# A change to a kernel

A Trainium2 kernel in raw Bass. Each change is traced through the code before it is run; then its result is given, and at the end why.

## The inputs

The reference program's inputs, by name, type and shape:

~~~text
x: float32 [16, 112, 112, 96]
L0_conv_qkv_w: float32 [96, 288]
L0_conv_qkv_b: float32 [288]
L0_conv_proj_w: float32 [96, 96]
L0_conv_proj_b: float32 [96]
L0_conv_rel_bias: float32 [169, 3]
L0_conv_ln1_g: float32 [96]
L0_conv_ln1_b: float32 [96]
L0_conv_ln2_g: float32 [96]
L0_conv_ln2_b: float32 [96]
L0_conv_fc1_w: float32 [96, 384]
L0_conv_fc1_b: float32 [384]
L0_conv_fc2_w: float32 [384, 96]
L0_conv_fc2_b: float32 [96]
L1_conv_dw_kernel: float32 [3, 3, 1, 96]
L1_conv_dw_bias: float32 [96]
L1_conv_pw_kernel: float32 [1, 1, 96, 96]
L1_conv_pw_bias: float32 [96]
L1_conv_gamma: float32 [96]
L1_conv_beta: float32 [96]
L1_conv_moving_mean: float32 [96]
L1_conv_moving_var: float32 [96]
~~~

## The kernel

This version passes the check below. Parts that the changes do not touch are left out, as marked.

~~~python
from contextlib import ExitStack
import numpy as np
import concourse.bass as bass
from concourse import mybir
ALU = mybir.AluOpType
ACT = mybir.ActivationFunctionType
F32 = mybir.dt.float32
AX_X = mybir.AxisListType.X
WS, SHIFT = 7, 3
NT = WS * WS
HW, C, HEADS = 112, 96, 3
HD = C // HEADS
NWIN = HW // WS
TOK = WS * HW
PT_ = WS * NWIN
HALF = TOK // 2
HID = 4 * C
# ... lines 18 to 25 stand in the diff
MASKED = -100.0
MAP_W = HW + 2
AREA = 10
AREAS = 5
TOP_ROWS, LOW_ROWS = 5, 2
# ... lines 31 to 37 stand in the diff
                     moving_mean, moving_var, eye, rolled_eye, mask, head_blocks, out):
    B = x.shape[0]
    NS = B * NWIN
    LOOPS = (NS - 3 - LOOP_FIRST) // UNROLL
    x_chunks = x.rearrange("b h (c j) f -> (b h c) (j f)", j=WS)
    out_rows = out.rearrange("b h w f -> (b h) w f")
    def nth(strip, tiles, tile):
        if isinstance(strip, int) and strip > NS - 1:
            return tiles * NS
        return tiles * strip + tile + 1
    def wait(eng, sem, count):
        if isinstance(count, int) and count <= 0:
            return
        eng.wait_ge(sem, count)
    def has(strip):
        return not isinstance(strip, int) or 0 <= strip < NS
# ... lines 54 to 58 left out
    def steps(eng, step, first=-2):
# ... lines 60 to 68 left out
    def area_of_strip(s):
        k = s % NWIN
        own = k % 2 + (k + 1) // NWIN + is_zero(s % (2 * NWIN), 2 * NWIN) * 3 \
            + is_zero((s + NWIN) % (2 * NWIN), 2 * NWIN) * 4
        return own * AREA
    def area_below_strip(s):
        k = (s + 1) % NWIN
        below = k % 2 + (k + 1) // NWIN + is_zero((s + 1) % (2 * NWIN), 2 * NWIN) * 4 \
            + is_zero((s + 1 + NWIN) % (2 * NWIN), 2 * NWIN) * 3
        return below * AREA
    with ExitStack() as ctx:
        def sb(name, *shape):
            return ctx.enter_context(nc.sbuf_tensor(name, list(shape), F32))
        def sem(name):
# ... lines 83 to 91 stand in the diff
        wpw = sb("wpw", C + 1, C)
        taps = sb("taps", C, 9)
        cols = sb("cols", C, 8)
        bqkv = sb("bqkv", C, 3)
        bfc1 = sb("bfc1", 128, MC)
        minus_half = sb("minus_half", 128, WS)
        table_load = sb("table_load", 1, 2)
        x_in = sb("x_in", PT_, 4, WS, C)
        xn = sb("xn", PT_, WS, C)
        x1 = sb("x1", PT_, WS, C)
        x1n = sb("x1n", PT_, WS, C)
        o_tile = sb("o_tile", HW, 2, WS, C)
# ... lines 104 to 121 stand in the diff
                ("offset", (WS,)))} for i in (1, 2)]
        bank = [ctx.enter_context(nc.psum_tensor(f"bank{i}", [128, 512], F32)) for i in range(8)]
        const_loaded, rows_loaded = sem("const_loaded"), sem("rows_loaded")
        bias_loaded, row_moved = sem("bias_loaded"), sem("row_moved")
        pool_cleared, dve_set, pe_set, pool_set = sem("pool_cleared"), sem("dve_set"), sem("pe_set"), sem("pool_set")
# ... lines 127 to 137 stand in the diff
        xn_ready, x1n_ready = sem("xn_ready"), sem("x1n_ready")
        s_biased, max_ready, sum_done, rec_ready = sem("s_biased"), sem("max_ready"), sem("sum_done"), sem("rec_ready")
        v_ready, y_ready, x1_ready = sem("v_ready"), sem("y_ready"), sem("x1_ready")
        stats_done = [sem("stats1_done"), sem("stats2_done")]
        parts_done = [sem("parts1_done"), sem("parts2_done")]
        halves_done = [sem("halves1_done"), sem("halves2_done")]
        ln_ready = [sem("ln1_ready"), sem("ln2_ready")]
        top_done, low_done = sem("top_done"), sem("low_done")
        shifted, p_ready = sem("shifted"), sem("p_ready")
        rstd_done = [sem("rstd1_done"), sem("rstd2_done")]
        scale_ready = [sem("scale1_ready"), sem("scale2_ready")]
        xn_rest, x1n_rest = sem("xn_rest"), sem("x1n_rest")
        bias0 = hT[:, 0, 0:HEADS * NT]
        maskt = hT[:, 1, 0:4 * NT].rearrange("p (a b m) -> p a b m", a=2, b=2)
        pw_raw = hT[0:C, 2, 0:C]
        qkv_raw = hT[0:C, 2, C:4 * C]
        proj_row = hT[0:1, 2, 4 * C:5 * C]
        w1_raw = x1T[:, 0:HID]
        rows = x1[0:1].rearrange("p j f -> p (j f)")
        proj_b_row, pw_b_row, beta_row, mean_row = (
            rows[:, i * C:(i + 1) * C] for i in range(4))
        scratch = x1n[0:1].rearrange("p j f -> p (j f)")
        row_a, row_b, pw_row = (scratch[:, i * C:(i + 1) * C] for i in range(3))
        ones, bn_diag = xn[0:C, 0], xn[0:C, 1]
        var_eps, inv_std, bn_factor = (xn[0:C, 2, i:i + 1] for i in range(3))
        block = ctx.enter_context(nc.Block())
# ... lines 164 to 170 stand in the diff
                (taps[:], dw_kernel),
                (bqkv[:], qkv_b),
                (bfc1[:], fc1_b),
            ] + [(cols[:, i:i + 1], v.rearrange("(f u) -> f u", u=1))
                 for i, v in enumerate((ln1_g, ln1_b, ln2_g, ln2_b, fc2_b, dw_bias, gamma, moving_var))]
            for dst, src in const:
                sp.dma_start(dst, src).then_inc(const_loaded, 16)
            for dst, src in ((proj_b_row, proj_b), (pw_b_row, pw_bias), (beta_row, beta),
                             (mean_row, moving_mean)):
                sp.dma_start(dst, src.rearrange("(u f) -> u f", u=1)).then_inc(rows_loaded, 16)
            def load(t, phase):
                s = t + 3
                if not has(s):
                    return
                slot = (phase + 3) % UNROLL
                wait(sp, x1_ready, nth(t - 1, 2, 1))
                image, k = s // NWIN, s % NWIN
                first = (image * HW + k * WS + SHIFT) * NWIN
                wrapped = (image * HW + (k + 1) % NWIN * WS) * NWIN
                top = (WS - SHIFT) * NWIN
# ... lines 191 to 204 stand in the diff
                    return
                slot = phase % 2
                wait(sp, out_ready, nth(i, 2, 1))
                image, k = i // NWIN, (i + 1) % NWIN
                top = image * HW + k * WS + 2
                low = image * HW + (k + 1) % NWIN * WS
                for row, at, n in ((top, 0, TOP_ROWS), (low, TOP_ROWS, LOW_ROWS)):
                    sp.dma_start(out_rows[bass.ds(start(row, B * HW - n), n)].rearrange("r w f -> w r f"),
# ... lines 213 to 219 stand in the diff
            sp.wait_ge(dve_set, 6)
            sp.dma_start(wproj[C:C + 1], proj_row).then_inc(row_moved, 16)
            sp.wait_ge(dve_set, 11)
            sp.dma_start(wpw[C:C + 1], pw_row).then_inc(row_moved, 16)
            sp.wait_ge(pool_cleared, 1)
            side = 2 * WS - 1
            for jx in range(WS):
                for ry in range(WS):
                    n = jx * WS + ry
                    src = rel_bias_rt[:, WS - 1 - jx:side - jx, WS - 1 - ry:side - ry]
                    sp.dma_start(bias0[n:n + 1], src).then_inc(bias_loaded, 16)
            sp.wait_ge(bias_loaded, 16 * NT)
            sp.dma_start(bias0[64:64 + NT], bias0[0:NT]).then_inc(bias_loaded, 16)
            sp.wait_ge(dve_cleared, 2)
            steps(sp, step, first=-1)
            stores = [(NS + 1) // 2, NS // 2]
            sp.wait_ge(out_stored[1], 32 * stores[0])
            sp.wait_ge(out_stored[0], 32 * stores[1])
# ... lines 238 to 244 stand in the diff
            for m in range(MC):
                pe.matmul(bank[1][:, m:m + 1], w1_raw[:, m * 128:(m + 1) * 128], cols[:, 3:4], start=True, stop=True)
            pe.matmul(bank[2][0:1, 0:C], cols[:, 5:6], pw_raw, start=True, stop=True).then_inc(pe_set, 1)
            pe.wait_ge(dve_set, 3)
            pe.matmul(bank[3][0:1, 0:C], bqkv[:, 2:3], wproj[0:C], start=True, stop=True).then_inc(pe_set, 1)
            pe.wait_ge(dve_set, 10)
            pe.matmul(bank[4][0:C, 0:C], ones, bn_diag, start=True, stop=True).then_inc(pe_set, 1)
            pe.wait_ge(dve_set, 12)
            pe.wait_ge(row_moved, 32)
            pe.wait_ge(pool_cleared, 2)
            pe.wait_ge(dve_cleared, 2)
            def scores(t):
# ... lines 257 to 307 stand in the diff
                for i, (js, b) in enumerate(((range(4, 7), 0), (range(0, 4), 7))):
                    if i == 0:
                        wait(pe, x1n_rest, nth(t - 1, 1, 0))
                        wait(pe, s_biased, nth(t, 3, 0))
# ... lines 312 to 314 left out
                    for a, j in enumerate(js):
                        mm = pe.transpose(bank[b][0:C, a * PT_:(a + 1) * PT_], x1n[:, j, :], ident[0:PT_, 0:PT_])
                    mm.then_inc(x1t_psum, 1)
            def hidden(t, half):
                if not has(t - 1):
                    return
                for i in range(MC * half, MC * (half + 1)):
# ... lines 322 to 325 left out
                    if i < 2:
                        wait(pe, k_copied, nth(t + 1, 2, i))
                    elif i == 2:
                        wait(pe, x1t_ready, nth(t - 1, 2, 1))
                    else:
                        wait(pe, h_ready, nth(t - 1, 6, i - 3))
                    pe.matmul(bank[5 + i % 3][:, 0:n * PT_], w1[:, m * 128:(m + 1) * 128],
                              x1T[:, first * PT_:(first + n) * PT_], start=True, stop=True).then_inc(h_psum, 1)
            def second_layer(t):
                if not has(t - 1):
                    return
                for half, (first, n) in enumerate(((0, 4), (4, 3))):
                    wait(pe, h_ready, nth(t - 1, 6, 3 * half + 2))
                    if half == 0:
                        wait(pe, x1t_ready, nth(t - 1, 2, 0))
                    else:
                        wait(pe, v_ready, nth(t + 1, 2, 0))
                        wait(pe, s_biased, nth(t, 3, 1))
                    for a in range(n):
                        j = first + a
                        for m in range(MC):
                            mm = pe.matmul(bank[half][0:PT_, a * C:(a + 1) * C], hT[:, m, j * PT_:(j + 1) * PT_],
# ... lines 348 to 385 stand in the diff
                    return
                wait(pe, xn_ready, nth(t + 2, 1, 0))
                wait(pe, xn_rest, nth(t + 2, 1, 0))
                js, perm, b = ((range(3, 7), ident[0:PT_, 0:PT_], 7), (range(0, 3), roll[:], 0))[i]
                if i == 0:
                    wait(pe, h_ready, nth(t - 1, 6, 5))
                else:
                    wait(pe, y_ready, nth(t - 1, 2, 0))
                for a, j in enumerate(js):
                    mm = pe.transpose(bank[b][0:C, a * PT_:(a + 1) * PT_], xn[:, j, :], perm)
                mm.then_inc(xt_psum, 1)
            def pointwise(t, phase):
                if not has(t - 4):
# ... lines 399 to 401 left out
                for i, ((first, n), b) in enumerate(zip(HALVES, (3, 4))):
                    wait(pe, q_ready, nth(t + 1, 2, i))
                    wait(pe, ymap_ready, nth(t - 2, 2, 1))
                    wait(pe, out_ready, nth(t - 5, 2, i))
                    for a in range(n):
                        mm = pe.matmul(bank[b][0:HW, a * C:(a + 1) * C], acc[:, phase % 2, first + a, :], wpw[:],
                                       start=True, stop=True)
                    mm.then_inc(pw_psum, 1)
# ... lines 410 to 420 stand in the diff
                    mm.then_inc(yt_psum, 1)
# ... lines 422 to 428 stand in the diff
                    for a in range(n):
                        j = first + a
                        col = j - SHIFT if j >= SHIFT else j - SHIFT + WS
                        mm = pe.matmul(bank[b][0:PT_, a * C:(a + 1) * C],
                                       attnT[:, col * WS:(col + 1) * WS, :], wproj[:],
                                       start=True, stop=True)
                    mm.then_inc(proj_psum, 1)
# ... lines 436 to 458 stand in the diff
        @block.scalar
        def _(act):
            act.wait_ge(dve_set, 12)
            act.wait_ge(pool_cleared, 2)
            act.wait_ge(dve_cleared, 2)
# ... lines 464 to 477 stand in the diff
                                   bias=bqkv[:, 0:1], scale=SCALE).then_inc(q_ready, 1)
# ... lines 479 to 486 stand in the diff
            def outputs(t, phase):
                if not has(t - 4):
                    return
                slot = phase % 2
                wait(act, out_stored[slot], 32 * ((t - 4) // 2))
                for i, ((first, n), b) in enumerate(zip(HALVES, (3, 4))):
                    wait(act, pw_psum, nth(t - 4, 2, i))
                    act.copy(o_tile[:, slot, first:first + n],
                             bank[b][0:HW, 0:n * C].rearrange("p (r f) -> p r f", r=n)).then_inc(out_ready, 1)
            def normalise(which, s, dst, src, ready):
                b = ln[which]
                wait(act, scale_ready[which], nth(s, 1, 0))
                for j in range(ACT_NORM):
                    last = act.activation(dst[:, j], src[:, j], ACT.Identity, bias=b["offset"][:, j:j + 1],
                                          scale=b["rstd"][:, j:j + 1])
                last.then_inc(ready, 1)
            def x1_turned(t):
                if not has(t - 1):
                    return
                wait(act, h_psum, nth(t - 2, 6, 5))
                for i, (first, n, b) in enumerate(((4, 3, 0), (0, 4, 7))):
                    wait(act, x1t_psum, nth(t - 1, 2, i))
                    act.copy(x1T[:, first * PT_:(first + n) * PT_], bank[b][0:C, 0:n * PT_]).then_inc(x1t_ready, 1)
            def gelus(t):
                if not has(t - 1):
# ... lines 512 to 514 left out
                for i in range(2 * MC):
                    half, m = i // MC, i % MC
                    first, n = ((0, 4), (4, 3))[half]
# ... lines 518 to 547 stand in the diff
                first, n, b = ((0, 4, 7), (4, 3, 0))[i]
                wait(act, v_psum, nth(t + 1, 2, 1))
                wait(act, xt_psum, nth(t + 2, 2, i))
                src = bank[b][0:C, 0:n * PT_].rearrange("p (n w) -> p n w", w=NWIN)
                dst = xT[:].rearrange("p (w n) -> p n w", w=NWIN)[:, first * WS:(first + n) * WS, :]
                act.copy(dst, src).then_inc(xt_ready, 1)
            def into_map(t, phase):
                if not has(t - 1):
# ... lines 556 to 559 left out
                area = area_of_strip(s)
                if phase == 0:
                    parts = [(0, 4, area + 2), (4, 3, area + 6 + (s % NWIN + 1) // NWIN)]
# ... lines 563 to 569 stand in the diff
                        dst = ymap[:, bass.ds(start(row, AREAS * AREA - nr), nr), 1:1 + HW].rearrange("p r (c j) -> p j r c", j=WS)
                        last = act.activation(dst[:, first:first + n], src[:, :, r0:r0 + nr, :], ACT.Relu,
                                              bias=cols[:, 4:5])
                    last.then_inc(ymap_ready, 1)
            def step(t, phase):
                queries(t)
                if has(t - 1):
# ... lines 577 to 582 left out
                for g in range(3):
                    exps(t, g)
                if has(t + 2):
# ... lines 586 to 594 stand in the diff
            steps(act, step)
        @block.vector
        def _(dve):
            dve.memset(attnT[C:C + 1], 1.0)
            dve.memset(acc[C:C + 1], 1.0)
            dve.memset(ones, 1.0).then_inc(dve_set, 1)
# ... lines 601 to 621 stand in the diff
            dve.tensor_scalar(var_eps, cols[:, 7:8], BN_EPS, None, ALU.add).then_inc(dve_set, 1)
            dve.wait_ge(pool_set, 1)
            dve.tensor_tensor(bn_factor, inv_std, cols[:, 6:7], ALU.mult).then_inc(dve_set, 1)
            dve.wait_ge(dve_set, 9)
            dve.tensor_scalar(bn_diag, ident[0:C, 0:C], bn_factor, None, ALU.mult).then_inc(dve_set, 1)
            dve.tensor_tensor(row_a, bank[2][0:1, 0:C], pw_b_row, ALU.add).then_inc(row_step, 1)
# ... lines 628 to 631 left out
            dve.tensor_tensor(row_a, row_b, bank[4][0:1, 0:C], ALU.mult).then_inc(row_step, 1)
            dve.wait_ge(row_step, 3)
            dve.tensor_tensor(pw_row, row_a, beta_row, ALU.add).then_inc(dve_set, 1)
            dve.tensor_tensor(wpw[0:C], bank[4][0:C, 0:C], pw_raw, ALU.mult).then_inc(dve_set, 1)
            dve.wait_ge(dve_set, 12)
            dve.wait_ge(dve_cleared, 2)
            dve.wait_ge(pool_cleared, 2)
# ... lines 639 to 684 stand in the diff
                c = t - 3
                if not has(c):
                    return
                dy, dx = i // 3 - 1, i % 3
                top = area_below_strip(c) + 1 + dy
                low = top + TOP_ROWS + ((c + 1) % NWIN + 1) // NWIN
                if i == 0:
                    wait(dve, ymap_ready, nth(c + 1, 2, 1))
                    wait(dve, pw_psum, nth(t - 5, 2, 1))
                for row, at, n, done in ((top, 0, TOP_ROWS, top_done), (low, TOP_ROWS, LOW_ROWS, low_done)):
                    src = ymap[:, bass.ds(start(row, AREAS * AREA - n), n), dx:dx + HW]
                    dst = acc[0:C, (phase + 1) % 2, at:at + n, :]
                    if i == 0:
                        dve.tensor_scalar(dst, src, taps[:, 0:1], None, ALU.mult).then_inc(done, 1)
                    else:
                        wait(dve, done, nth(c, 9, i - 1))
                        dve.scalar_tensor_tensor(out=dst, in0=src, scalar=taps[:, i:i + 1], in1=dst,
                                                 op0=ALU.mult, op1=ALU.add).then_inc(done, 1)
# ... lines 703 to 720 stand in the diff
                    last = dve.bn_stats(b["stats"][:, j], src[:, j])
                last.then_inc(stats_done[which], 1)
                st = b["stats"]
                wait(dve, stats_done[which], nth(s, 1, 0))
                dve.tensor_tensor(b["sum"][:], st[:, :, 1], st[:, :, 4], ALU.add)
                dve.tensor_tensor(b["diff"][:], st[:, :, 1], st[:, :, 4], ALU.subtract)
                dve.tensor_tensor(b["dev"][:], st[:, :, 2], st[:, :, 5], ALU.add).then_inc(parts_done[which], 1)
                wait(dve, parts_done[which], nth(s, 1, 0))
                dve.tensor_scalar(b["minus_mean"][:], b["sum"][:], -0.5, None, ALU.mult)
                dve.scalar_tensor_tensor(out=b["between"][:], in0=b["diff"][:], scalar=0.25, in1=b["diff"][:],
                                         op0=ALU.mult, op1=ALU.mult)
                dve.tensor_scalar(b["within"][:], b["dev"][:], 1.0 / C, eps, ALU.mult, ALU.add)\
                    .then_inc(halves_done[which], 1)
                wait(dve, halves_done[which], nth(s, 1, 0))
                dve.tensor_tensor(b["var_eps"][:], b["between"][:], b["within"][:], ALU.add)\
                    .then_inc(ln_ready[which], 1)
            def norm_x(t, phase):
                if not has(t + 2):
                    return
                slot = (phase + 2) % UNROLL
                wait(dve, xn_ready, nth(t + 1, 1, 0))
                wait(dve, xn_rest, nth(t + 1, 1, 0))
                wait(dve, x_loaded[slot], 32 * ((t + 2) // UNROLL + 1))
                norm_stats(0, t + 2, x_in[:, slot], LN_EPS)
            def add_x1(t):
# ... lines 746 to 750 left out
                for i, (first, n) in enumerate(((0, 4), (4, 3))):
                    wait(dve, y_psum, nth(t - 1, 2, i))
                    js = slice(first, first + n)
                    dve.tensor_tensor(x1[:, js], bank[i][0:PT_, 0:n * C].rearrange("p (j f) -> p j f", j=n),
                                      x1[:, js], ALU.add).then_inc(y_ready, 1)
            def add_x(t, phase):
# ... lines 757 to 759 left out
                for i, (first, n, b) in enumerate(((0, 4, 5), (4, 3, 7))):
                    wait(dve, proj_psum, nth(t, 2, i))
                    js = slice(first, first + n)
                    dve.tensor_tensor(x1[:, js], bank[b][0:PT_, 0:n * C].rearrange("p (j f) -> p j f", j=n),
                                      x_in[:, phase, js], ALU.add).then_inc(x1_ready, 1)
# ... lines 765 to 789 left out
        def _(pool):
# ... lines 791 to 793 left out
            pool.memset(prob[:], 0.0).then_inc(pool_cleared, 1)
            pool.wait_ge(pool_cleared, 2)
            pool.wait_ge(dve_set, 8)
            pool.tensor_tensor(inv_std, var_eps, minus_half[0:C, 0:1], ALU.pow).then_inc(pool_set, 1)
# ... lines 798 to 815 stand in the diff
                wait(pool, ln_ready[which], nth(s, 1, 0))
                pool.tensor_tensor(b["rstd"][:], b["var_eps"][:], minus_half[0:PT_], ALU.pow)\
                    .then_inc(rstd_done[which], 1)
                wait(pool, rstd_done[which], nth(s, 1, 0))
                pool.tensor_tensor(b["offset"][:], b["minus_mean"][:], b["rstd"][:], ALU.mult)\
                    .then_inc(scale_ready[which], 1)
                for j in range(ACT_NORM, WS):
                    last = pool.tensor_scalar(dst[:, j], src[:, j], b["minus_mean"][:, j:j + 1],
                                              b["rstd"][:, j:j + 1], ALU.add, ALU.mult)
                last.then_inc(done, 1)
            def step(t, phase):
                if has(t - 1):
# ... lines 828 to 832 left out
                if has(t + 2):
# ... lines 834 to 838 left out
_F = "float32"
# ... lines 840 to 845 left out
def constants():
    eye = np.eye(128, dtype=_F)
# ... lines 848 to 851 left out
    col, row = np.arange(NT) // WS, np.arange(NT) % WS
# ... lines 853 to 855 left out
    mask = np.zeros((128, 2, 2, NT), _F)
    for last_strip in range(2):
        for last_pair in range(2):
# ... lines 859 to 863 left out
    first, second = slice(0, NT), slice(64, 64 + NT)
# ... lines 865 to 869 left out
def kernel(**inputs):
# ... lines 871 to 879 left out
    for name in _INS:
        a = np.asarray(inputs[name])
        if name.endswith("rel_bias"):
            side = 2 * WS - 1
# ... lines 884 to 898 left out
~~~

## The check

Each version is built for the chip and then run in the instruction-level simulator with its race detector on. The run must end, and the outputs must be finite and agree with the reference within bounds. A version can fail by a data race, a semaphore race, a deadlock, NaN or inf, wrong values, a read of memory that it has not written, or a refusal by the build. The simulator fills memory that was never written with NaN and refuses most reads of bytes that still belong to an earlier tile. The race detector takes semaphore waits and drains, with what follows from them, as order. Queue order serves between TensorE's matmuls and transposes, except in the row-tile case below; on another engine it does not order a compute instruction's write after an earlier compute instruction's read, whatever the distance. It also counts as data races, when nothing orders them, two engines on one PSUM bank and 32-partition quadrant, reads included; two matmuls from different row tiles of one tiling mode into one bank and quadrant; and two Pool instructions in which different Q7 cores both read or both write the same 16 partitions, the cores being counted from each operand's start partition. A wait on an engine's compute instruction covers its earlier compute instructions. Most reads of SBUF or PSUM bytes last written under another tensor's name are refused, padding included.

## Change 1, to the kernel above

~~~diff
--- before.py
+++ after.py
@@ -18,8 +18,8 @@
 MC = HID // 128
 PAIRS = NWIN // 2
 PAIR = 64 + NT
-GROUPS = [(0, 3), (3, 3), (6, 2)]
-HEAD_ORDER = ((0, 1, 2), (2, 0, 1))
+SLOTS = HEADS * PAIRS
+QUADS = PAIRS // 2
 HALVES = ((0, 4), (4, 3))
 SCALE = float(HD) ** -0.5
 LN_EPS, BN_EPS = 1e-4, 1e-3
@@ -31,7 +31,6 @@
 ACT_NORM = HALVES[0][1]
 LOOP_FIRST = 6
 BIAS_LOADS = NT + 1
-KEYS = 4 * 16
 UNROLL = 4
 def swin_conv_kernel(nc, x, qkv_w, qkv_b, proj_w, proj_b, rel_bias_rt, ln1_g, ln1_b, ln2_g, ln2_b,
                      fc1_w, fc1_b, fc2_w, fc2_b, dw_kernel, dw_bias, pw_kernel, pw_bias, gamma, beta,
@@ -83,9 +82,8 @@
             return ctx.enter_context(nc.semaphore(name))
         ident = sb("ident", 128, 128)
         roll = sb("roll", PT_, PT_)
-        heads = sb("heads", 128, 4, C)
-        table = sb("table", 128, 2, PAIRS * HEADS, NT)
-        wqkv = sb("wqkv", C, 2 * C + 4 * HD)
+        table = sb("table", 128, 2, SLOTS, NT)
+        wqkv = sb("wqkv", C, 3 * C)
         wproj = sb("wproj", C + 1, C)
         w1 = sb("w1", C, HID)
         w2 = sb("w2", 128, MC, C)
@@ -104,18 +102,17 @@
         xT = sb("xT", C, TOK)
         qT = sb("qT", C, TOK)
         kT = sb("kT", C, TOK)
-        kbd = sb("kbd", C, HEADS + 1, TOK)
-        prob = sb("prob", 128, PAIRS * HEADS, 64)
-        vbd = sb("vbd", 128, 2, NWIN * C)
-        probT = sb("probT", PAIR, 4, 3, PAIR)
+        prob = sb("prob", 128, SLOTS, 64)
+        vw = sb("vw", 128, 2, QUADS, 2, C)
+        probT = sb("probT", PAIR, HEADS, QUADS, PAIR)
         attnT = sb("attnT", C + 1, NT, NWIN)
         x1T = sb("x1T", C, TOK)
         hT = sb("hT", 128, MC, TOK)
         acc = sb("acc", C + 1, 2, WS, HW)
         ymap = sb("ymap", C, AREAS * AREA, MAP_W)
-        smax = sb("smax", 128, PAIRS * HEADS)
-        ssum = sb("ssum", 128, PAIRS * HEADS)
-        srec = sb("srec", 128, PAIRS * HEADS)
+        smax = sb("smax", 128, SLOTS)
+        ssum = sb("ssum", 128, SLOTS)
+        srec = sb("srec", 128, SLOTS)
         ln = [{name: sb(f"{name}{i}", PT_, *shape) for name, shape in
                (("stats", (WS, 6)), ("sum", (WS,)), ("diff", (WS,)), ("dev", (WS,)), ("between", (WS,)),
                 ("within", (WS,)), ("minus_mean", (WS,)), ("var_eps", (WS,)), ("rstd", (WS,)),
@@ -127,11 +124,10 @@
         dve_cleared, row_step = sem("dve_cleared"), sem("row_step")
         x_loaded = [sem(f"x_loaded{i}") for i in range(4)]
         out_stored = [sem(f"out_stored{i}") for i in range(2)]
-        k_ready = sem("k_ready")
         xt_psum, q_psum, k_psum, v_psum = sem("xt_psum"), sem("q_psum"), sem("k_psum"), sem("v_psum")
         s_psum, pt_psum, o_psum, proj_psum = sem("s_psum"), sem("pt_psum"), sem("o_psum"), sem("proj_psum")
         x1t_psum, h_psum, y_psum, yt_psum = sem("x1t_psum"), sem("h_psum"), sem("y_psum"), sem("yt_psum")
-        pw_psum = sem("pw_psum")
+        pw_psum, values_gate = sem("pw_psum"), sem("values_gate")
         xt_ready, q_ready, k_copied, exp_done = sem("xt_ready"), sem("q_ready"), sem("k_copied"), sem("exp_done")
         pt_ready, o_ready, x1t_ready = sem("pt_ready"), sem("o_ready"), sem("x1t_ready")
         h_ready, ymap_ready, out_ready = sem("h_ready"), sem("ymap_ready"), sem("out_ready")
@@ -164,7 +160,7 @@
         @block.sync
         def _(sp):
             const = [
-                (ident[:], eye), (roll[:], rolled_eye), (heads[:], head_blocks), (maskt, mask),
+                (ident[:], eye), (roll[:], rolled_eye), (maskt, mask),
                 (qkv_raw, qkv_w), (wproj[0:C], proj_w), (w1_raw, fc1_w),
                 (w2[:], fc2_w.rearrange("(m p) n -> p m n", p=128)),
                 (pw_raw, pw_kernel.rearrange("a b i o -> (a b i) o")),
@@ -191,14 +187,6 @@
                 dst = x_in[:, slot].rearrange("p j f -> p (j f)")
                 sp.dma_start(dst[0:top], x_chunks[bass.ds(start(first, B * HW * NWIN - top), top)]).then_inc(x_loaded[slot], 16)
                 sp.dma_start(dst[top:PT_], x_chunks[bass.ds(start(wrapped, B * HW * NWIN - (PT_ - top)), PT_ - top)]).then_inc(x_loaded[slot], 16)
-            def spread_keys(t):
-                if not has(t + 1):
-                    return
-                wait(sp, s_psum, nth(t, 3, 2))
-                wait(sp, k_copied, nth(t + 1, 2, 1))
-                for h, part in ((0, 1), (1, 2), (2, 0), (2, 3)):
-                    hp = slice(h * HD, (h + 1) * HD)
-                    sp.dma_start(kbd[hp, part, :], kT[hp, :]).then_inc(k_ready, 16)
             def store(t, phase):
                 i = t - 4
                 if not has(i):
@@ -213,7 +201,6 @@
                                  o_tile[:, slot, at:at + n]).then_inc(out_stored[slot], 16)
             def step(t, phase):
                 load(t, phase)
-                spread_keys(t)
                 store(t, phase)
             load(-3, 1)
             load(-2, 2)
@@ -238,7 +225,7 @@
         @block.tensor
         def _(pe):
             pe.wait_ge(dve_cleared, 1)
-            pe.wait_ge(const_loaded, 16 * 20)
+            pe.wait_ge(const_loaded, 16 * 19)
             pe.wait_ge(rows_loaded, 16 * 4)
             for i in range(3):
                 pe.matmul(bank[0][0:C, i:i + 1], qkv_raw[:, i * C:(i + 1) * C], cols[:, 1:2], start=True, stop=True)
@@ -257,51 +244,46 @@
                 if not has(t):
                     return
                 wait(pe, q_ready, nth(t, 2, 1))
-                wait(pe, k_ready, KEYS * nth(t, 1, 0))
-                for g, (first, n) in enumerate(GROUPS):
-                    if g == 0:
-                        wait(pe, xt_ready, nth(t + 1, 2, 1))
-                    elif g == 1:
-                        wait(pe, y_ready, nth(t - 2, 2, 1))
-                    else:
-                        wait(pe, ymap_ready, nth(t - 2, 2, 1))
-                    for p in range(n):
-                        for side in range(2):
-                            w = 2 * (first + p) + side
-                            mm = pe.matmul(bank[g][64 * side:64 * side + NT, p * HEADS * NT:(p + 1) * HEADS * NT],
-                                           qT[:, w * NT:(w + 1) * NT],
-                                           kbd[:, 1 - (first + p) % 2:4 - (first + p) % 2, w * NT:(w + 1) * NT],
-                                           start=True, stop=True)
-                    mm.then_inc(s_psum, 1)
+                wait(pe, k_copied, nth(t, 2, 1))
+                wait(pe, xt_ready, nth(t + 1, 2, 1))
+                wait(pe, y_ready, nth(t - 2, 2, 1))
+                wait(pe, pt_ready, nth(t - 1, 3, 0))
+                for p in range(PAIRS):
+                    for side in range(2):
+                        at = slice((2 * p + side) * NT, (2 * p + side + 1) * NT)
+                        for h in range(HEADS):
+                            hp = slice(h * HD, (h + 1) * HD)
+                            mm = pe.matmul(bank[h][64 * side:64 * side + NT, p * NT:(p + 1) * NT],
+                                           qT[hp, at], kT[hp, at], start=True, stop=True)
+                mm.then_inc(s_psum, 1)
             def queries_keys(t):
                 if not has(t + 1):
                     return
                 wait(pe, xt_ready, nth(t + 1, 2, 1))
                 for u in range(2):
-                    if u == 0:
-                        wait(pe, pt_ready, nth(t - 1, 4, 1))
-                    else:
-                        wait(pe, ymap_ready, nth(t - 2, 2, 0))
+                    wait(pe, pt_ready, nth(t - 1, 3, u + 1))
+                    wait(pe, ymap_ready, nth(t - 2, 2, u))
                     pe.matmul(bank[3 + u][0:C, 0:HALF], wqkv[:, 0:C], xT[:, u * HALF:(u + 1) * HALF],
                               start=True, stop=True).then_inc(q_psum, 1)
                 for u in range(2):
                     if u == 0:
                         wait(pe, x1_ready, nth(t - 1, 2, 0))
                     else:
-                        wait(pe, o_ready, nth(t - 1, 3, 1))
+                        wait(pe, o_ready, nth(t - 1, 1, 0))
                     pe.matmul(bank[5 + u][0:C, 0:HALF], wqkv[:, C:2 * C], xT[:, u * HALF:(u + 1) * HALF],
                               start=True, stop=True).then_inc(k_psum, 1)
-            def values(t, tiles):
+            def values(t, i):
                 if not has(t + 1):
                     return
-                for i in tiles:
-                    wait(pe, s_biased, nth(t, 3, i + 1))
-                    for j in range(8):
-                        for side in range(2):
-                            rhs = wqkv[:, 2 * C + side * 2 * HD:2 * C + (side + 1) * 2 * HD]
-                            mm = pe.matmul(bank[1 + i][64 * side:64 * side + NT, j * 2 * HD:(j + 1) * 2 * HD],
-                                           xT[:, (8 * i + j) * NT:(8 * i + j + 1) * NT], rhs, start=True, stop=True)
-                    mm.then_inc(v_psum, 1)
+                wait(pe, s_biased, nth(t, 3, i + 1))
+                for q in range(2 * i, 2 * i + 2):
+                    for side in range(2):
+                        for odd in range(2):
+                            w = 4 * q + 2 * odd + side
+                            at = (2 * (q % 2) + side) * C
+                            mm = pe.matmul(bank[1 + i][64 * odd:64 * odd + NT, at:at + C],
+                                           xT[:, w * NT:(w + 1) * NT], wqkv[:, 2 * C:], start=True, stop=True)
+                mm.then_inc(v_psum, 1)
             def turn_x1(t):
                 if not has(t - 1):
                     return
@@ -348,38 +330,33 @@
                                            w2[:, m, :], start=(m == 0), stop=(m == MC - 1))
                     mm.then_inc(y_psum, 1)
             prob_flat = prob[0:PAIR].rearrange("p a m -> p (a m)")
-            def turn_probs(t, d):
-                wait(pe, p_ready, nth(t, 3, (2 * d + 1) // 3))
-                if d == 0:
+            def turn_probs(t, h):
+                wait(pe, p_ready, nth(t, 3, h))
+                if h == 0:
                     wait(pe, v_ready, nth(t + 1, 2, 1))
-                elif d < 3:
-                    wait(pe, q_ready, nth(t + 1, 2, d - 1))
-                    wait(pe, out_ready, nth(t - 4, 2, d - 1))
                 else:
-                    wait(pe, pt_ready, nth(t, 4, 0))
-                b = bank[(2, 3, 4, 2)[d]]
-                for i, slot in enumerate((0, 4, 2)):
-                    mm = pe.transpose(b[0:PAIR, i * PAIR:(i + 1) * PAIR], prob_flat[:, (6 * d + slot) * 64:][:, 0:PAIR],
+                    wait(pe, q_ready, nth(t + 1, 2, h - 1))
+                    wait(pe, out_ready, nth(t - 4, 2, h - 1))
+                for q in range(QUADS):
+                    mm = pe.transpose(bank[2 + h][0:PAIR, q * PAIR:(q + 1) * PAIR],
+                                      prob_flat[:, (h * PAIRS + 2 * q) * 64:][:, 0:PAIR],
                                       ident[0:PAIR, 0:PAIR])
                 mm.then_inc(pt_psum, 1)
-            def weigh_values(t, phase, d):
-                if d == 0:
+            def weigh_values(t, phase, h):
+                if h == 0:
                     wait(pe, v_ready, nth(t, 2, 1))
-                    wait(pe, h_ready, nth(t - 1, 6, 3))
-                if d == 2:
                     wait(pe, h_ready, nth(t - 1, 6, 4))
-                wait(pe, pt_ready, nth(t, 4, d))
-                if d == 3:
-                    wait(pe, xt_ready, nth(t + 2, 2, 0))
-                b, v = bank[(5, 5, 6, 7)[d]], vbd[:, phase % 2]
-                for j in range(4):
-                    w = 4 * d + j
-                    at = (w % 8) * NT
-                    side = 64 * (j % 2)
-                    for h in range(HEADS):
-                        mm = pe.matmul(b[h * HD:(h + 1) * HD, at:at + NT], v[0:PAIR, w * C + h * HD:w * C + (h + 1) * HD],
-                                       probT[:, d, j // 2 if h < 2 else 2, side:side + NT], start=True, stop=True)
-                if d > 0:
+                wait(pe, pt_ready, nth(t, 3, h))
+                pe.sem_inc(values_gate, 1)
+                for q in range(QUADS):
+                    for side in range(2):
+                        for odd in range(2):
+                            rows = slice(64 * odd, 64 * odd + NT)
+                            at = (2 * q + side) * NT
+                            mm = pe.matmul(bank[5 + odd][h * HD:(h + 1) * HD, at:at + NT],
+                                           vw[rows, phase % 2, q, side, h * HD:(h + 1) * HD],
+                                           probT[rows, h, q, 64 * side:64 * side + NT], start=True, stop=True)
+                if h == HEADS - 1:
                     mm.then_inc(o_psum, 1)
             def turn_x(t, i):
                 if not has(t + 2):
@@ -410,11 +387,10 @@
             def turn_y(t):
                 if not has(t - 1):
                     return
-                for i, (first, n, b) in enumerate(((0, 4, 4), (4, 3, 2))):
+                for i, (first, n, b) in enumerate(((0, 4, 3), (4, 3, 4))):
                     wait(pe, y_ready, nth(t - 1, 2, i))
-                    wait(pe, pt_ready, nth(t, 4, i + 2))
-                    if i == 0:
-                        wait(pe, out_ready, nth(t - 4, 2, 1))
+                    wait(pe, pt_ready, nth(t, 3, i + 1))
+                    wait(pe, out_ready, nth(t - 4, 2, i))
                     for a in range(n):
                         mm = pe.transpose(bank[b][0:C, a * PT_:(a + 1) * PT_], x1[:, first + a, :],
                                           ident[0:PT_, 0:PT_])
@@ -422,7 +398,7 @@
             def project(t):
                 if not has(t):
                     return
-                wait(pe, o_ready, nth(t, 3, 2))
+                wait(pe, o_ready, nth(t, 1, 0))
                 for i, (first, n, b) in enumerate(((0, 4, 5), (4, 3, 7))):
                     if i == 1:
                         wait(pe, xt_ready, nth(t + 2, 2, 0))
@@ -436,23 +412,21 @@
             def step(t, phase):
                 scores(t)
                 queries_keys(t)
-                values(t, (0,))
+                values(t, 0)
                 turn_x1(t)
-                values(t, (1,))
+                values(t, 1)
                 hidden(t, 0)
                 hidden(t, 1)
                 pointwise(t, phase)
                 second_layer(t)
                 turn_x(t, 0)
                 if has(t):
-                    for d in range(3):
-                        turn_probs(t, d)
+                    for h in range(HEADS):
+                        turn_probs(t, h)
                 turn_x(t, 1)
                 if has(t):
-                    weigh_values(t, phase, 0)
-                    turn_probs(t, 3)
-                    for d in range(1, 4):
-                        weigh_values(t, phase, d)
+                    for h in range(HEADS):
+                        weigh_values(t, phase, h)
                 turn_y(t)
                 project(t)
             steps(pe, step)
@@ -464,14 +438,13 @@
             def exps(t, g):
                 if not has(t):
                     return
-                first, n = GROUPS[g]
                 wait(act, shifted, nth(t, 3, g))
-                p = prob[:, HEADS * first:HEADS * (first + n), 0:NT]
+                p = prob[:, g * PAIRS:(g + 1) * PAIRS, 0:NT]
                 act.activation(p, p, ACT.Exp).then_inc(exp_done, 1)
             def queries(t):
                 if not has(t + 1):
                     return
-                wait(act, s_psum, nth(t, 3, 2))
+                wait(act, s_psum, nth(t, 1, 0))
                 for u in range(2):
                     wait(act, q_psum, nth(t + 1, 2, u))
                     act.activation(qT[:, u * HALF:(u + 1) * HALF], bank[3 + u][0:C, 0:HALF], ACT.Identity,
@@ -479,8 +452,7 @@
             def keys(t, u):
                 if not has(t + 1):
                     return
-                if u == 0:
-                    wait(act, k_ready, KEYS * nth(t, 1, 0))
+                wait(act, s_psum, nth(t, 1, 0))
                 wait(act, k_psum, nth(t + 1, 2, u))
                 act.activation(kT[:, u * HALF:(u + 1) * HALF], bank[5 + u][0:C, 0:HALF], ACT.Identity,
                                bias=bqkv[:, 1:2]).then_inc(k_copied, 1)
@@ -518,30 +490,29 @@
                     wait(act, h_psum, nth(t - 1, 6, i))
                     act.activation(hT[:, m, first * PT_:(first + n) * PT_], bank[5 + i % 3][:, 0:n * PT_],
                                    ACT.Gelu_apprx_tanh, bias=bfc1[:, m:m + 1]).then_inc(h_ready, 1)
-            def probs_turned(t, tiles):
-                if not has(t):
-                    return
-                wait(act, o_psum, nth(t - 1, 3, 2))
-                for d in tiles:
-                    wait(act, pt_psum, nth(t, 4, d))
-                    act.copy(probT[:, d].rearrange("p i n -> p (i n)"), bank[(2, 3, 4, 2)[d]][0:PAIR, 0:3 * PAIR])\
-                        .then_inc(pt_ready, 1)
+            def probs_turned(t, h):
+                if not has(t):
+                    return
+                wait(act, o_psum, nth(t - 1, 1, 0))
+                wait(act, pt_psum, nth(t, 3, h))
+                act.copy(probT[:, h].rearrange("p q n -> p (q n)"), bank[2 + h][0:PAIR, 0:QUADS * PAIR])\
+                    .then_inc(pt_ready, 1)
             def attention_out(t):
                 if not has(t):
                     return
                 wait(act, proj_psum, nth(t - 1, 2, 1))
+                wait(act, o_psum, nth(t, 1, 0))
                 far = (WS - SHIFT) * WS
-                dst = attnT[0:C].rearrange("p n w -> p w n")
-                for u, (first, n, b) in enumerate(((0, 8, 5), (8, 4, 6), (12, 4, 7))):
-                    wait(act, o_psum, nth(t, 3, u))
-                    at = (first % 8) * NT
-                    src = bank[b][0:C, at:at + n * NT].rearrange("p (w n) -> p w n", w=n)
-                    act.copy(dst[:, first:first + n, 0:far], src[:, :, 0:far])
-                    inner = min(n, NWIN - 1 - first)
-                    last = act.copy(dst[:, first + 1:first + 1 + inner, far:], src[:, 0:inner, far:])
-                    if inner < n:
-                        last = act.copy(dst[:, 0, far:], src[:, inner, far:])
-                    last.then_inc(o_ready, 1)
+                slots = attnT[0:C].rearrange("p n (q o s) -> p o q s n", q=QUADS, o=2)
+                outs = [bank[5 + odd][0:C, 0:PAIRS * NT].rearrange("p (q s n) -> p q s n", q=QUADS, s=2)
+                        for odd in range(2)]
+                for odd in range(2):
+                    act.copy(slots[:, odd, :, :, 0:far], outs[odd][:, :, :, 0:far])
+                shifted_slots = attnT[0:C].rearrange("p n (q k) -> p q k n", q=QUADS)
+                act.copy(shifted_slots[:, :, 1:3, far:], outs[0][:, :, :, far:])
+                act.copy(shifted_slots[:, :, 3, far:], outs[1][:, :, 0, far:])
+                act.copy(shifted_slots[:, 1:QUADS, 0, far:], outs[1][:, 0:QUADS - 1, 1, far:])
+                act.copy(shifted_slots[:, 0, 0, far:], outs[1][:, QUADS - 1, 1, far:]).then_inc(o_ready, 1)
             def x_turned(t, i):
                 if not has(t + 2):
                     return
@@ -563,7 +534,7 @@
                 else:
                     parts = [(0, 7, area + 2)]
                 parts.append((5, 2, area_below_strip(s)))
-                for i, ((first, n), b) in enumerate(zip(HALVES, (4, 2))):
+                for i, ((first, n), b) in enumerate(zip(HALVES, (3, 4))):
                     wait(act, yt_psum, nth(s, 2, i))
                     src = bank[b][0:C, 0:n * PT_].rearrange("p (j r c) -> p j r c", j=n, r=WS)
                     for r0, nr, row in parts:
@@ -586,9 +557,9 @@
                     wait(act, xt_psum, nth(t + 1, 2, 1))
                     normalise(0, t + 2, xn, x_in[:, (phase + 2) % UNROLL], xn_ready)
                 outputs(t, phase)
-                probs_turned(t, range(0, 3))
                 x_turned(t, 0)
-                probs_turned(t, range(3, 4))
+                for h in range(HEADS):
+                    probs_turned(t, h)
                 x_turned(t, 1)
                 attention_out(t)
                 into_map(t, phase)
@@ -601,21 +572,15 @@
             for b in range(3):
                 last = dve.memset(bank[b][:], 0.0)
             last.then_inc(dve_cleared, 1)
-            dve.memset(kbd[:], 0.0)
             dve.memset(ymap[:], 0.0).then_inc(dve_cleared, 1)
-            dve.wait_ge(const_loaded, 16 * 20)
+            dve.wait_ge(const_loaded, 16 * 19)
             dve.wait_ge(rows_loaded, 16 * 4)
             dve.wait_ge(pe_set, 1)
             dve.tensor_tensor(bfc1[:], bank[1][:, 0:MC], bfc1[:], ALU.add).then_inc(dve_set, 1)
             dve.tensor_tensor(bqkv[:], bank[0][0:C, 0:3], bqkv[:], ALU.add).then_inc(dve_set, 1)
             dve.wait_ge(dve_set, 3)
             dve.tensor_scalar(bqkv[:, 0:1], bqkv[:, 0:1], SCALE, None, ALU.mult).then_inc(dve_set, 1)
-            dve.tensor_scalar(wqkv[:, 0:2 * C], qkv_raw[:, 0:2 * C], cols[:, 0:1], None, ALU.mult)
-            raw_heads = qkv_raw[:, 2 * C:3 * C].rearrange("p (h f) -> p h f", h=HEADS)
-            v_heads = wqkv[:, 2 * C:].rearrange("p (h f) -> p h f", h=4)
-            dve.tensor_scalar(v_heads[:, 0:2], raw_heads[:, 0:3:2], cols[:, 0:1], None, ALU.mult)
-            dve.tensor_scalar(v_heads[:, 2:4], raw_heads[:, 1:3], cols[:, 0:1], None, ALU.mult)\
-                .then_inc(dve_set, 1)
+            dve.tensor_scalar(wqkv[:], qkv_raw, cols[:, 0:1], None, ALU.mult).then_inc(dve_set, 1)
             dve.wait_ge(pe_set, 2)
             dve.tensor_tensor(proj_row, bank[3][0:1, 0:C], proj_b_row, ALU.add).then_inc(dve_set, 1)
             dve.tensor_scalar(w1[:], w1_raw, cols[:, 2:3], None, ALU.mult).then_inc(dve_set, 1)
@@ -639,46 +604,39 @@
             dve.wait_ge(row_moved, 32)
             def build_table():
                 dve.wait_ge(bias_loaded, 16 * BIAS_LOADS)
-                slots = table[:].rearrange("p l (q h) m -> p l q h m", h=HEADS)
+                slots = table[:].rearrange("p l (h q) m -> p l h q m", h=HEADS)
                 for last_strip in range(2):
-                    for pairs, last_pair in ((range(0, PAIRS, 2), 0), (range(1, PAIRS - 2, 2), 0),
-                                             (range(PAIRS - 1, PAIRS), 1)):
-                        n = len(pairs)
+                    for first, n, last_pair in ((0, PAIRS - 1, 0), (PAIRS - 1, 1, 1)):
                         m = maskt[:, last_strip, last_pair].unsqueeze(1).broadcast_to([128, n, NT])
-                        for i, h in enumerate(HEAD_ORDER[pairs[0] % 2]):
+                        for h in range(HEADS):
                             b = bias0[:, h * NT:(h + 1) * NT].unsqueeze(1).broadcast_to([128, n, NT])
-                            last = dve.tensor_tensor(slots[:, last_strip, pairs[0]:pairs[-1] + 1:2, i], b, m, ALU.add)
+                            last = dve.tensor_tensor(slots[:, last_strip, h, first:first + n], b, m, ALU.add)
                 last.then_inc(dve_set, 1)
                 dve.wait_ge(dve_set, 13)
             def add_bias(t, phase, g):
                 if not has(t):
                     return
-                first, n = GROUPS[g]
+                at = slice(g * PAIRS, (g + 1) * PAIRS)
                 if g == 0:
-                    wait(dve, pt_psum, nth(t - 1, 4, 3))
-                wait(dve, s_psum, nth(t, 3, g))
+                    wait(dve, pt_psum, nth(t - 1, 3, 2))
+                wait(dve, s_psum, nth(t, 1, 0))
                 which = (t % NWIN + 1) // NWIN if phase == UNROLL - 1 else 0
                 bias = (table[:, which] if isinstance(which, int) else table[:, bass.ds(start(which, 1), 1)].squeeze(1))
-                dst = prob[:, HEADS * first:HEADS * (first + n), 0:NT]
-                dve.tensor_tensor(dst,
-                                  bank[g][:, 0:n * HEADS * NT].rearrange("p (a m) -> p a m", m=NT),
-                                  bias[:, HEADS * first:HEADS * (first + n)],
-                                  ALU.add).then_inc(s_biased, 1)
+                dve.tensor_tensor(prob[:, at, 0:NT],
+                                  bank[g][:, 0:PAIRS * NT].rearrange("p (a m) -> p a m", m=NT),
+                                  bias[:, at], ALU.add).then_inc(s_biased, 1)
             def find_max(t, g):
                 if not has(t):
                     return
-                first, n = GROUPS[g]
-                at = slice(HEADS * first, HEADS * (first + n))
+                at = slice(g * PAIRS, (g + 1) * PAIRS)
                 wait(dve, s_biased, nth(t, 3, g))
                 dve.tensor_reduce(smax[:, at], prob[:, at, 0:NT], AX_X, ALU.max).then_inc(max_ready, 1)
             def add_up(t, g):
                 if not has(t):
                     return
-                first, n = GROUPS[g]
-                at = slice(HEADS * first, HEADS * (first + n))
+                at = slice(g * PAIRS, (g + 1) * PAIRS)
                 wait(dve, exp_done, nth(t, 3, g))
-                p = prob[:, HEADS * first:HEADS * (first + n), 0:NT]
-                dve.tensor_reduce(ssum[:, at], p, AX_X, ALU.add).then_inc(sum_done, 1)
+                dve.tensor_reduce(ssum[:, at], prob[:, at, 0:NT], AX_X, ALU.add).then_inc(sum_done, 1)
                 wait(dve, sum_done, nth(t, 3, g))
                 dve.reciprocal(srec[:, at], ssum[:, at]).then_inc(rec_ready, 1)
             def tap(t, phase, i):
@@ -703,18 +661,10 @@
             def values(t, phase, i):
                 if not has(t + 1):
                     return
-                wait(dve, o_psum, nth(t - 1, 3, 2))
+                wait(dve, o_psum, nth(t - 1, 1, 0))
                 wait(dve, v_psum, nth(t + 1, 2, i))
-                src = bank[1 + i][:].rearrange("p (g w h f) -> p g w h f", g=2, w=4, h=2)
-                dst = vbd[:, (phase + 1) % 2, 8 * i * C:8 * (i + 1) * C].rearrange(
-                    "p (g w h f) -> p g w h f", g=2, w=4, h=HEADS)
-                dve.tensor_tensor(dst[:, :, :, 0:2].rearrange("p g w h f -> p (g w) h f"),
-                                  src[:, :, :, 0].rearrange("p g w f -> p (g w) f").unsqueeze(2).broadcast_to([128, 8, 2, HD]),
-                                  heads[:, 0, 0:2 * HD].rearrange("p (h f) -> p h f", h=2).unsqueeze(1).broadcast_to([128, 8, 2, HD]),
-                                  ALU.mult)
-                dve.tensor_tensor(dst[:, :, :, 2], src[:, :, :, 1],
-                                  heads[:, :, 2 * HD:].unsqueeze(1).broadcast_to([128, 2, 4, HD]),
-                                  ALU.mult).then_inc(v_ready, 1)
+                dve.tensor_copy(vw[:, (phase + 1) % 2, 2 * i:2 * i + 2].rearrange("p q s f -> p (q s f)"),
+                                bank[1 + i][:, 0:4 * C]).then_inc(v_ready, 1)
             def norm_stats(which, s, src, eps):
                 b = ln[which]
                 for j in range(WS):
@@ -798,18 +748,18 @@
             def shift(t, g):
                 if not has(t):
                     return
-                first, n = GROUPS[g]
+                at = slice(g * PAIRS, (g + 1) * PAIRS)
                 wait(pool, max_ready, nth(t, 3, g))
-                p = prob[:, HEADS * first:HEADS * (first + n), 0:NT]
-                m = smax[:, HEADS * first:HEADS * (first + n)].unsqueeze(2).broadcast_to([128, HEADS * n, NT])
+                p = prob[:, at, 0:NT]
+                m = smax[:, at].unsqueeze(2).broadcast_to([128, PAIRS, NT])
                 pool.tensor_tensor(p, p, m, ALU.subtract).then_inc(shifted, 1)
             def divide(t, g):
                 if not has(t):
                     return
-                first, n = GROUPS[g]
+                at = slice(g * PAIRS, (g + 1) * PAIRS)
                 wait(pool, rec_ready, nth(t, 3, g))
-                p = prob[:, HEADS * first:HEADS * (first + n), 0:NT]
-                r = srec[:, HEADS * first:HEADS * (first + n)].unsqueeze(2).broadcast_to([128, HEADS * n, NT])
+                p = prob[:, at, 0:NT]
+                r = srec[:, at].unsqueeze(2).broadcast_to([128, PAIRS, NT])
                 pool.tensor_tensor(p, p, r, ALU.mult).then_inc(p_ready, 1)
             def root(which, s, dst, src, done):
                 b = ln[which]
~~~

### Trace

1. The diff, hunk by hunk.
 - Constants: `SLOTS` = 24 and `QUADS` = 4 replace `GROUPS`/`HEAD_ORDER`; `KEYS` goes.
 - Buffers: `heads`, `kbd` and `vbd` go; `vw` [128,2,4,2,96] is new; `probT` becomes [113,3,4,113]; `wqkv` narrows to 288 columns.
 - Semaphores: `k_ready` goes, `values_gate` comes.
 - SP: the `heads` load and `spread_keys` go; `const_loaded` is awaited at 16*19 on PE and DVE.
 - PE: `scores` runs per head into banks 0-2; `queries_keys` has new waits; `values` fills banks 1, 2; `turn_probs` uses banks 2-4; `weigh_values` uses banks 5, 6; `turn_y` uses banks 3, 4.
 - ACT: `exps`, `queries`, `keys`, `probs_turned`, `attention_out`, `into_map` and the step order.
 - DVE: `wqkv` scaling, the table, softmax indices, `values`. Pool: `shift` and `divide` indices.

2. Space and setup. `vw` takes 1536 floats per partition where `vbd` took 3072; `probT` stays at 12*113; `kbd` and `heads` vanish. SBUF use falls. One load leaves `const`, so 20 becomes 19 in both waits. The three scaling instructions become one with a single `dve_set` increment, so the later values 10, 12 and 13 keep their meaning. The `kbd` memset carried no increment; `dve_cleared` still reaches 2.

3. Window and slot mapping. `scores` puts window 2p+side at partitions 64*side, slot h*8+p, with queries on partitions and keys on columns. `turn_probs` takes 113 columns from `(h * PAIRS + 2 * q) * 64`: pair 2q, its zero padding (the Pool memset), then pair 2q+1. After the transpose the partition is 64*odd+key and the column 64*side+query, which is window 4q+2*odd+side. `values` computes `w = 4 * q + 2 * odd + side` onto partitions 64*odd, at (2*(q%2)+side)*96. For i=1, q=3, side=1 this is columns 288-383, inside the copied 384. The same q and side index `vw` in `weigh_values`. The mapping agrees.

4. `attention_out`. Window w sends tokens from 28 upward to slot w+1 mod 16. Odd=0: windows 4q+s go to k=1,2. Odd=1, s=0: 4q+2 goes to k=3. Odd=1, s=1: 4q+3 goes to k=0 of q+1, and window 15 to slot 0. The four copies cover 8+4+3+1 = 16 windows. The shapes match: [96,4,2,21], [96,4,21], [96,3,21], [96,21]. Closed.

5. Table. `"p l (h q) m"` with h=3 puts slot h*8+q where scores place it; pairs 0-6 take mask 0 and pair 7 mask 1. `add_bias` reads 392 columns on all 128 partitions. Are partitions 49-63 written in PSUM? `dve.memset(bank[b][:], 0.0)` for b=0..2 covers them under the same tensors.

6. Row tiles. `scores` contracts 32 rows starting at 0, 32 or 64, so heads are different row tiles. Do two share a bank and quadrant? The output is `bank[h]`, one bank per head. `weigh_values` contracts 49 rows from 0 or 64, into `bank[5 + odd]`, again one bank per row tile. Moving and stationary operands start on the same partition. The Trainium skill's TensorE page ties row tile to input start and column tile to output start, at 0/32/64/96; 49 rows from 64 end at 113 and 49 output rows from 64 likewise. Legal.

7. Completion across row tiles. `s_psum` rises only on pair 7, side 1, head 2, and `o_psum` only in h=2. Do those cover the other row tiles? The TensorE page says matmuls complete in program order and that one increment on the last tile is sound. Thus `queries` and `keys`, both waiting `nth(t, 1, 0)`, may overwrite `qT` and `kT`.

8. Banks 0-2 at `scores(t)`. Bank 0 was last written by `turn_x(t-1, 1)`, read by ACT: `xt_ready` (t+1) covers it. Bank 1 was last written by the second half of `second_layer(t-1)`: `y_ready, nth(t - 2, 2, 1)`. Bank 2 was last written by head 0's turned probabilities: `pt_ready, nth(t - 1, 3, 0)`. Afterwards `turn_x1` and the two `values` wait `s_biased` 0, 1, 2 respectively.

9. First trips. At t=0 the last two counts are not positive and are skipped, yet `values(-1, i)` filled banks 1 and 2. Is DVE's copy finished before `scores(0)`? The remaining chain is `xt_ready` for strip 1, from x normalised after DVE's `norm_x(-1)`. It covers the copies if DVE issues `values` before `norm_x`; the DVE step body (lines 765-789) is left out. The old scores wrote banks 1 and 2 at t=0 under the same `xt_ready` wait, with only `q_ready` and `k_ready` beside it, and neither of those leads back to `v_ready`. No ordering is removed here. At t=1, `turn_probs(0, 0)` has waited `v_ready` of strip 1.

10. Banks 3 and 4 within a step: queries, pointwise, heads 1 and 2, `turn_y`. Queries wait `pt_ready(t-1,3,u+1)` and `ymap_ready(t-2,2,u)`, the previous step's last reader. Pointwise waits `q_ready`. Heads 1, 2 wait `q_ready` and `out_ready(t-4)`. `turn_y` waits `pt_ready, nth(t, 3, i + 1)`. `into_map` reads (3, 4) in the same order. At t=NS the `nth` clamp gives 3*NS, which is reached. Closed.

11. Banks 5-7. Keys wait `x1_ready(t-1)` on bank 5 and `o_ready(t-1,1,0)` on bank 6. `hidden` tiles 3 and 4 end in banks 5 and 6; `h_ready(t-1,6,4)` covers both before `weigh_values`. `project` waits `o_ready` before bank 5. Bank 7 loses a user, and `project` keeps `xt_ready(t+2,2,0)`.

12. SBUF reuse. `vw` is rewritten after `o_psum(t-1)`, and weighing reads slot `phase % 2` after `v_ready(t,2,1)`. `probT` waits `o_psum(t-1)`. `prob` waits `pt_psum, nth(t - 1, 3, 2)`. `attnT` waits `proj_psum(t-1)`. Group h of `prob` is exactly slots 8h..8h+7, so `p_ready` h suffices.

13. Deadlock. PE now needs `p_ready` 2 before `turn_x(t, 1)`. That comes from exps, `add_up` and `divide`, and no printed wait on that path needs the second x transpose of this step. ACT runs `x_turned(0)`, three `probs_turned`, `x_turned(1)`; PE issues the matching sources in that order. The hidden step bodies could only add an edge through an x transpose of t+2, and the printed waits on `xt_psum` before it use t+1. No cycle is found.

14. `values_gate` is incremented three times per strip and never awaited, so no wait can race with it. It is a sequencer increment and carries no completion claim; ordering rests on `pt_ready`, waited just before it. `head_blocks` stays as an unused argument.

15. Weighing. No certain fault appears. The riskiest new access is the row-tiled `weigh_values` writing banks 5 and 6, closed by `h_ready(t-1,6,4)`, one bank per `odd`, and `o_psum` on the final matmul. What remains open is the hidden DVE order in step 9 and the acceptance of the bare increment. The forecast is a pass.

Verdict before the run: it passes the check (chance of passing: 75 in 100).

### Result

The version passed the check. It also gave the right result on a Trainium2 chip.

## Why change 1 passed

A near version was refused by the build:

~~~text
AssertionError: matmul: the stationary operand (lhsT) lowers to [[833, 97], [17, 7], [1, 16]], which must be a [K, M] pattern with exactly one free dimension (got 3 dims including the partition dim); slice or rearrange lhsT so its free dims merge (the compiler back end: "RHS AP can only have one free dimension")
  line 431, in _: steps(pe, step)
  line 60, in steps: step(t, t % UNROLL)
  line 430, in step: project(t)
  line 407, in project: mm = pe.matmul(bank[b][0:PT_, a * C:(a + 1) * C],
~~~

From that version to this one (the hunks that bear on the fault; 2 others are left out):

~~~diff
--- before.py
+++ after.py
@@ -106,5 +106,5 @@
         vw = sb("vw", 128, 2, QUADS, 2, C)
         probT = sb("probT", PAIR, HEADS, QUADS, PAIR)
-        attnT = sb("attnT", C + 1, NT, NWIN + 1)
+        attnT = sb("attnT", C + 1, NT, NWIN)
         x1T = sb("x1T", C, TOK)
         hT = sb("hT", 128, MC, TOK)
@@ -406,5 +407,5 @@
                         col = j - SHIFT if j >= SHIFT else j - SHIFT + WS
                         mm = pe.matmul(bank[b][0:PT_, a * C:(a + 1) * C],
-                                       attnT[:, col * WS:(col + 1) * WS, 0:NWIN], wproj[:],
+                                       attnT[:, col * WS:(col + 1) * WS, :], wproj[:],
                                        start=True, stop=True)
                     mm.then_inc(proj_psum, 1)
@@ -503,11 +504,14 @@
                 wait(act, o_psum, nth(t, 1, 0))
                 far = (WS - SHIFT) * WS
-                near_slots = attnT[0:C, 0:far, 0:NWIN].rearrange("p n (q o s) -> p o q s n", q=QUADS, o=2)
-                far_slots = attnT[0:C, far:, 1:NWIN + 1].rearrange("p n (q o s) -> p o q s n", q=QUADS, o=2)
+                slots = attnT[0:C].rearrange("p n (q o s) -> p o q s n", q=QUADS, o=2)
+                outs = [bank[5 + odd][0:C, 0:PAIRS * NT].rearrange("p (q s n) -> p q s n", q=QUADS, s=2)
+                        for odd in range(2)]
                 for odd in range(2):
-                    src = bank[5 + odd][0:C, 0:PAIRS * NT].rearrange("p (q s n) -> p q s n", q=QUADS, s=2)
-                    act.copy(near_slots[:, odd], src[:, :, :, 0:far])
-                    act.copy(far_slots[:, odd], src[:, :, :, far:])
-                act.copy(attnT[0:C, far:, 0], bank[6][0:C, PAIRS * NT - (NT - far):PAIRS * NT]).then_inc(o_ready, 1)
+                    act.copy(slots[:, odd, :, :, 0:far], outs[odd][:, :, :, 0:far])
+                shifted_slots = attnT[0:C].rearrange("p n (q k) -> p q k n", q=QUADS)
+                act.copy(shifted_slots[:, :, 1:3, far:], outs[0][:, :, :, far:])
+                act.copy(shifted_slots[:, :, 3, far:], outs[1][:, :, 0, far:])
+                act.copy(shifted_slots[:, 1:QUADS, 0, far:], outs[1][:, 0:QUADS - 1, 1, far:])
+                act.copy(shifted_slots[:, 0, 0, far:], outs[1][:, QUADS - 1, 1, far:]).then_inc(o_ready, 1)
             def x_turned(t, i):
                 if not has(t + 2):
~~~

The place that could most easily have broken is the stationary operand in `project`. The message states the rule: the matmul's lhsT must be a [K, M] pattern with exactly one free dimension.

In the near version `attnT` was `sb("attnT", C + 1, NT, NWIN + 1)` and the operand took `0:NWIN`. Each of the 7 token rows then gave 16 elements out of a pitch of 17, so the pattern stayed `[[833, 97], [17, 7], [1, 16]]`, with 49 * 17 = 833. A step of 17 over a run of 16 cannot merge.

This version keeps `sb("attnT", C + 1, NT, NWIN)` and reads `attnT[:, col * WS:(col + 1) * WS, :]`. Pitch equals run, 16, so 7 * 16 = 112 elements form one free dimension.

The price is paid in `attention_out`. With no seventeenth slot, the far tokens can no longer be written as one shifted view and wrapped by column 0. Four copies replace it: `shifted_slots[:, :, 1:3, far:]`, `[:, :, 3, far:]`, `[:, 1:QUADS, 0, far:]` and `[:, 0, 0, far:]`, covering 8 + 4 + 3 + 1 = 16 windows.

The two versions also differ by `values_gate`; the message does not concern it, and this version without it is not run.

The trace in hindsight. Step 4 came nearest: it recounted the four copies as 16 windows and closed them. The operand in `project`, on which the near version failed, was never tested for one free dimension; the trace passed over that build rule. Step 9 rested on the left-out DVE order, and step 13 partly on left-out step bodies. The pass settles, for the simulator, the first-trip doubt of step 9 and the doubt in step 15 about the bare increment; the chip run gave the right result too.

To carry over. When a change pads or re-pitches a buffer that a matmul reads as its stationary operand, work out the lowered pattern and check that its free dimensions still merge into one.
